# A change to a kernel

A Trainium2 kernel in raw Bass. Each change is traced through the code before it is run; then its result is given, and at the end why.

## The inputs

The reference program's inputs, by name, type and shape:

~~~text
L0_attn_hidden_states: float32 [4, 512, 1024]
L0_attn_Wq: float32 [1024, 1024]
L0_attn_Wk: float32 [1024, 1024]
L0_attn_Wv: float32 [1024, 1024]
L0_attn_Wo: float32 [1024, 1024]
L0_ffn_weight: float32 [1024, 1024]
L0_ffn_bias: float32 [1024]
L0_ffn_gate_w: float32 [8, 1024]
L0_ffn_in_channel_scale: float32 [8, 1024]
L0_ffn_out_channel_scale: float32 [8, 1024]
~~~

## The kernel

This version passes the check below. Parts that the changes do not touch are left out, as marked.

~~~python
from contextlib import ExitStack
import concourse.bass as bass
from concourse import mybir
F32 = mybir.dt.float32
F32R = mybir.dt.float32r
ALU = mybir.AluOpType
ACT = mybir.ActivationFunctionType
AX = mybir.AxisListType
P = 128
BATCH, SEQ, EMBED = 4, 512, 1024
KT = EMBED // P
QT = SEQ // P
HEADS, HEAD_DIM = 16, 64
PAIRS = HEADS // 2
EXPERTS = 8
# ... lines 16 to 22 stand in the diff
SCORE_BANKS = (((3, 0),), ((2, 0), (0, 384)), ((1, 0),))
PT_BANKS = (((0, 0),), ((1, 0), (3, 384)), ((2, 0),))
PT_WIDTH = (512, 512, 256)
P_COL = {3: 0, 2: 512, 0: 896, 1: 1024}
PT_COL = {0: 0, 1: 512, 3: 896, 2: 1024}
def raw(ap):
    return ap.bitcast(F32)
# ... lines 30 to 35 left out
ROUNDS = tuple((j, 0, QT) for j in range(BATCH))
def round_of(tile):
    return tile // QT
def ffn_block(nc, block, io, keep, xn, xn_store, z_store):
    with ExitStack() as ctx:
        def sb(name, shape, dt):
            return ctx.enter_context(nc.sbuf_tensor(name, shape, dt))
        def psum(name, shape, dt=F32):
            return ctx.enter_context(nc.psum_tensor(name, shape, dt))
        sem = keep["sem"]
        x_tiles, xn_full, xs_full = keep["x_tiles"], keep["xn_full"], keep["xs_full"]
# ... lines 47 to 52 left out
        logit_t = sb("ff_logit_t", [P, SEQ], F32)
# ... lines 54 to 57 left out
        route_t = sb("ff_route_t", [P, 2, SEQ], F32R)
        gate_raw = sb("ff_gate_raw", [P, KT, STRIP], F32)
        xs_hi = sb("ff_xs_hi", [P, KT, SEQ], F32R)
        xs_lo = sb("ff_xs_lo", [P, KT, SEQ], F32R)
        out_sc = sb("ff_out_sc", [P, 2, HALF], F32)
        z = keep["z"]
        w_rows = keep["w_stage"]
        chan_rows = z
        tr_ps = psum("ff_tr", [P, 2, 4, P])
# ... lines 67 to 73 stand in the diff
            return tr_ps[:, b, :, :]
        w_in = [sem(f"ff_w_in{t}") for t in range(KT)]
        bias_in, gate_in, chan_in_sem = sem("ff_bias_in"), sem("ff_gate_in"), [sem(f"ff_chan_in{c}") for c in range(2)]
        idents, ident_copies = sem("ff_idents"), sem("ff_ident_copies")
        signed = sem("ff_signed")
        chan_hi, chan_lo = sem("ff_chan_hi"), sem("ff_chan_lo")
# ... lines 80 to 85 stand in the diff
                                                       sem("ff_route_tr"), sem("ff_route_sb"))
        route_zero = sem("ff_route_zero")
        sc_mm, scaled, xs_h, xs_l, xs_free = sem("ff_sc_mm"), sem("ff_scaled"), sem("ff_xs_h"), [sem(f"ff_xs_l{i}") for i in range(2)], sem("ff_xs_free")
        z_mm, osc_mm, osc_sb, z_mul, z_add = sem("ff_z_mm"), sem("ff_osc_mm"), sem("ff_osc_sb"), sem("ff_z_mul"), keep["z_add"]
        z_out = keep["z_out"]
        ALL_SCALED = KT * len(ROUNDS)
        def weight_row(t):
# ... lines 93 to 98 stand in the diff
            return QT * ROUNDS[r][0] + ROUNDS[r][2]
        @block.sync
        def _(sp):
            def load(n):
                slot = X_SLOT[n]
                before = [i for i in range(n) if X_SLOT[i] == slot]
                if before:
                    sp.wait_ge(x_tr, 2 * (before[-1] + 1))
                sp.dma_start(x_tile[n], io["x"][n * P:(n + 1) * P, :]).then_inc(x_in[slot], 16)
            def load_rows(t):
                sp.dma_start(weight_row(t), io["weight_t"][t * P:(t + 1) * P, :]).then_inc(w_in[t], 16)
# ... lines 110 to 116 stand in the diff
                sp.wait_ge(z_add, n + 1)
                sp.dma_start(z_store[n * P:(n + 1) * P, :], z[:, n % 2, :]).then_inc(z_out[n % 2], 16)
            load(0)
            load(1)
            sp.dma_start(gate_raw[:].rearrange("p k e -> p (k e)"), io["gate_t"]).then_inc(gate_in, 16)
# ... lines 122 to 132 left out
            sp.dma_start(keep["bias"][:], io["bias"].rearrange("(a n) -> a n", a=1).to_broadcast([P, EMBED])).then_inc(bias_in, 16)
            for n in range(6, 10):
# ... lines 135 to 141 stand in the diff
                    load(n)
# ... lines 143 to 148 stand in the diff
                        rows = w_rows[:, m, :].rearrange("p (k n) -> p k n", k=KT)
                        sp.dma_start(rows, io[w].rearrange("(k p) n -> p k n", p=P)[:, :, 0:P]).then_inc(keep["w_in"][m], 16)
                if j == BATCH - 1:
# ... lines 152 to 159 left out
        def _(pe):
            def x_transposes(n):
# ... lines 162 to 170 stand in the diff
                        last = pe.transpose(x_bank(n, b)[:, k, :], x_tile[n][:, (4 * b + k) * P:(4 * b + k + 1) * P],
                                            keep["ident"][:])
                    last.then_inc(x_tr, 1)
            def gate(r, tiles=range(QT)):
                cols = slice(tiles[0] * P, (tiles[-1] + 1) * P)
                pe.wait_ge(x_full, 2 * (QT * r + tiles[-1] + 1))
                if r >= 1:
                    pe.wait_ge(route_sb, r)
                strips = P // STRIP
                for k in range(0, KT, strips):
                    for c in range(strips):
                        last = pe.matmul(small_ps[c * STRIP:(c + 1) * STRIP, cols], gate_raw[:, k + c, :],
                                         xn_full[:, k + c, cols], start=(k == 0), stop=(k == KT - strips))
                if tiles[-1] == QT - 1:
                    last.then_inc(gate_mm, 1)
            def gate_transposes(r):
                pe.wait_ge(gate_sb, r + 1)
                for t in range(QT):
                    last = pe.transpose(small_ps[:, t * P:(t + 1) * P], logit_t[:, t * P:(t + 1) * P], keep["ident"][:])
                last.then_inc(gate_tr, 1)
            def warm(count):
                for _ in range(count):
                    pe.matmul(osc_ps[:], keep["ident_r"][:], keep["ident_r"][:].unsqueeze(1).to_broadcast([P, QT, P]),
                              start=True, stop=True)
            def route_transposes(r):
                pe.wait_ge(route_ok, 2 * (r + 1))
                for t in range(ROUNDS[r][2] - ROUNDS[r][1]):
                    last = pe.transpose(small_ps[:, t * P:(t + 1) * P].bitcast(F32R), route4[:, t, :], keep["ident_r"][:])
                last.then_inc(route_tr, 1)
            def in_scale(r, k):
# ... lines 201 to 207 stand in the diff
                          keep["chan_in"][:, k * P:(k + 1) * P], route_t[:, ROUNDS[r][0] % 2, toks],
                          start=True, stop=True).then_inc(sc_mm, 1)
            def ffn(n, ks):
                j, t = divmod(n, QT)
# ... lines 212 to 219 stand in the diff
                        h = k // 4
                        if 2 * n + h >= 1:
                            pe.wait_ge(osc_sb, 2 * n + h)
                        pe.matmul(osc_ps[:], route_t[:, j % 2, tok], keep["chan_out"][:, h * HALF:(h + 1) * HALF],
# ... lines 224 to 231 stand in the diff
                                             keep["sign_t"][:, k, o * HALF:(o + 1) * HALF],
                                             start=(k == 0 and part is xs_hi), stop=(k == KT - 1 and part is xs_lo))
                    if t == QT - 1 and k < KT - 1:
# ... lines 235 to 261 stand in the diff
                if j >= 1:
                    for k in range(4):
                        in_scale(j, k + 4)
                        ffn(QT * j, (k,))
                    ffn(QT * j, range(4, 6))
# ... lines 267 to 284 stand in the diff
                    if more:
                        x_transposes(m + 2)
                    ffn(QT * j + 1, range(7, KT))
                    ffn(QT * j + 2, range(2))
# ... lines 289 to 307 stand in the diff
                act.wait_ge(w_in[t], 16)
                act.activation(keep["sign_t"][:, t, :], weight_row(t), ACT.Sign).then_inc(signed, 1)
            def ln_root(i, count):
                act.wait_ge(ln_var, i + 1)
                act.activation(ln[:, 1, 0:count], ln[:, 0, 0:count], ACT.Sqrt).then_inc(ln_sqrt, 1)
            def x_high(n):
                j, t = divmod(n, QT)
                tok = slice(t * P, (t + 1) * P)
                if j == 1 and t == 0:
                    act.wait_ge(signed, KT)
                if j >= 2 and t == 0:
                    act.wait_ge(xn_out[j % 2], 32)
                    act.wait_ge(gate_mm, j - 1)
                for b in range(2):
                    ks = slice(4 * b, 4 * b + 4)
                    act.wait_ge(x_tr, 2 * n + b + 1)
# ... lines 324 to 330 stand in the diff
            def chan_high(c):
                act.wait_ge(chan_in_sem[c], 16)
                act.activation(keep[("chan_in", "chan_out")[c]][:], chan_rows[:, c, :], ACT.Copy).then_inc(chan_hi, 1)
            def route_exp(r):
                count = ROUNDS[r][2] - ROUNDS[r][1]
                act.wait_ge(shifted, r + 1)
                act.activation(route_e[:, 0:count, :], route[:, 0:count, :], ACT.Exp).then_inc(expd, 1)
            def exp_table():
                act.activation(route_e[0:1, 0, 0:1], ln[0:1, 1, 0:1], ACT.Exp)
            def route_copy(r):
                toks = tokens(r)
                act.wait_ge(route_tr, r + 1)
                act.activation(route_t[:, ROUNDS[r][0] % 2, toks], small_ps[:, 0:toks.stop - toks.start], ACT.Copy)\
                   .then_inc(route_sb, 1)
            def xs_high(r, ks):
                j, toks = ROUNDS[r][0], tokens(r)
                for k in ks:
                    act.wait_ge(scaled, KT * r + k + 1)
                    if j >= 1:
                        if k < KT - 1:
# ... lines 351 to 398 stand in the diff
                    for w in range(3):
                        act.wait_ge(keep["w_in"][w], 16)
                        act.activation(keep["w_hi"][w][:].rearrange("p k n -> p (k n)"), w_rows[:, w, :], ACT.Copy)\
                           .then_inc(keep["w_high"], 1)
                if more:
                    x_high(m)
                if more:
                    ln_root(2 * j + 3, 2)
                out_scale(n + 1, 0)
                if more:
                    x_high(m + 1)
                out_scale(n + 1, 1)
                if more:
                    x_high(m + 2)
                out_scale(n + 2, 0)
                if more:
                    x_high(m + 3)
                if m + 4 < BATCH * QT:
                    ln_root(2 * j + 4, 2)
                if more:
                    gate_copy(j + 1)
                out_scale(n + 2, 1)
                if more:
                    route_exp(j + 1)
                out_scale(n + 3, 0)
                if more:
                    route_copy(j + 1)
                out_scale(n + 3, 1)
                if more:
                    xs_high(j + 1, range(4))
        @block.vector
        def _(dve):
            chain = [0]
            roots = [0]
            def then(ins):
                chain[0] += 1
                ins.then_inc(ln_a, 1)
                dve.wait_ge(ln_a, chain[0])
            def ln_tile(n, t, halves=range(2)):
                slot = X_SLOT[n + t]
                dve.wait_ge(x_in[slot], 16 * X_SLOT[:n + t + 1].count(slot))
                for h in halves:
                    last = dve.bn_stats(stats[:, t, h, :], x_tile[n + t][:, h * HALF:(h + 1) * HALF])
                return last
            def ln_moments(last, count):
                then(last)
                for t in range(count):
                    last = dve.bn_aggr(moments[:, t, :], stats[:, t, :, :])
                then(last)
                dve.tensor_scalar(ln[:, 0, 0:count], moments[:, 0:count, 1], LN_EPS, None, ALU.add).then_inc(ln_var, 1)
            def ln_stats(n, count):
                for t in range(count):
                    last = ln_tile(n, t)
                ln_moments(last, count)
            def ln_inverse(count):
                roots[0] += 1
                dve.wait_ge(ln_sqrt, roots[0])
                then(dve.reciprocal(ln[:, 2, 0:count], ln[:, 1, 0:count]))
                then(dve.tensor_tensor(ln[:, 3, 0:count], ln[:, 2, 0:count], ln[:, 2, 0:count], ALU.mult))
                then(dve.tensor_tensor(ln[:, 4, 0:count], ln[:, 3, 0:count], ln[:, 0, 0:count], ALU.mult))
                then(dve.tensor_scalar(ln[:, 5, 0:count], ln[:, 4, 0:count], -0.5, 1.5, ALU.mult, ALU.add))
                then(dve.tensor_tensor(ln[:, 6, 0:count], ln[:, 2, 0:count], ln[:, 5, 0:count], ALU.mult))
            def ln_apply(n, t):
                dve.tensor_scalar(x_tile[n + t], x_tile[n + t], moments[:, t, 0:1], ln[:, 6, t:t + 1],
                                  ALU.subtract, ALU.mult).then_inc(normed, 1)
            def ln_finish(n, count):
                ln_inverse(count)
                for t in range(count):
                    ln_apply(n, t)
            def layer_norm(n):
                ln_stats(n, 2)
                ln_finish(n, 2)
            def x_low(n):
                j, t = divmod(n, QT)
                tok = slice(t * P, (t + 1) * P)
# ... lines 474 to 481 stand in the diff
                wide = [P, count, EXPERTS]
                dve.wait_ge(gate_tr, r + 1)
                terms = small_ps[:].rearrange("p (t c e) -> p t e c", t=QT, e=STRIP)[:, 0:count, 0:EXPERTS]
                then(dve.tensor_reduce(rt, terms, AX.X, ALU.add))
                then(dve.tensor_reduce(rm[:, 0, :], rt, AX.X, ALU.max))
                dve.tensor_tensor(rt, rt, rm[:, 0, :].unsqueeze(2).to_broadcast(wide), ALU.subtract).then_inc(shifted, 1)
                dve.wait_ge(expd, r + 1)
                then(dve.tensor_reduce(rm[:, 1, :], re, AX.X, ALU.add))
                then(dve.reciprocal(rm[:, 2, :], rm[:, 1, :]))
                then(dve.tensor_tensor(rt, re, rm[:, 2, :].unsqueeze(2).to_broadcast(wide), ALU.mult))
                if r >= 1:
                    dve.wait_ge(route_tr, r)
                else:
                    dve.wait_ge(route_zero, 1)
                dve.tensor_copy(route4[:, 0:count, 0:EXPERTS], rt)
                then(dve.tensor_copy(route4[:, 0:count, 64:64 + EXPERTS], rt))
                for c in (32, 96):
                    dve.tensor_tensor(route4[:, 0:count, c:c + EXPERTS], rt, raw(route4[:, 0:count, 0:EXPERTS]),
                                      ALU.subtract).then_inc(route_ok, 1)
            def scale(r, ks):
# ... lines 502 to 510 stand in the diff
                table = keep[("chan_in", "chan_out")[c]]
                dve.wait_ge(chan_hi, c + 1)
                dve.tensor_tensor(table[64:P, :], chan_rows[64:P, c, :], raw(table[64:P, :]), ALU.subtract).then_inc(chan_lo, 1)
            def z_scale(n):
                dve.wait_ge(z_mm, n + 1)
                dve.wait_ge(osc_sb, 2 * n + 2)
                if n >= 2:
                    dve.wait_ge(z_out[n % 2], 16 * (n // 2))
                dve.tensor_tensor(z[:, n % 2, :].rearrange("p (a b) -> p a b", a=2), z_ps[n % 2][:], out_sc[:],
                                  ALU.mult).then_inc(z_mul, 1)
            dve.wait_ge(idents, 2)
# ... lines 522 to 532 stand in the diff
            ln_tile(4, 0, (0,))
            scale(0, range(3, 4))
            ln_tile(4, 0, (1,))
            scale(0, range(4, 5))
            ln_tile(4, 1, (0,))
            scale(0, range(5, 6))
# ... lines 539 to 564 stand in the diff
                    x_low(m + 3)
                if m + 4 < BATCH * QT:
                    layer_norm(m + 4)
                if more:
                    router(j + 1)
                z_scale(n + 2)
                if more:
                    scale(j + 1, range(4))
                z_scale(n + 3)
        @block.gpsimd
        def _(pool):
            def xs_low(r, ks):
# ... lines 577 to 583 stand in the diff
                pool.tensor_tensor(z[:, n % 2, :], z[:, n % 2, :], keep["bias"][:], ALU.add).then_inc(z_add, 1)
            pool.memset(keep["ident"][:], 0.0).then_inc(idents, 1)
# ... lines 586 to 588 left out
            pool.memset(raw(route4[:]), 0.0).then_inc(route_zero, 1)
# ... lines 590 to 597 left out
            for j in range(1, BATCH):
# ... lines 599 to 601 left out
                for t in range(3):
                    z_bias(n + t)
                    if j == BATCH - 1:
                        pool.wait_ge(keep["w_high"], t + 1)
                        pool.tensor_tensor(keep["w_lo"][t][:].rearrange("p k n -> p (k n)"), w_rows[:, t, :],
                                           raw(keep["w_hi"][t][:]).rearrange("p k n -> p (k n)"), ALU.subtract)\
                            .then_inc(keep["w_ready"][t], 1)
                if j + 1 < BATCH:
# ... lines 610 to 612 left out
def attention_block(nc, block, io, keep, xn, xn_store, z_store, att_store, out):
    with ExitStack() as ctx:
        def sb(name, shape, dt):
            return ctx.enter_context(nc.sbuf_tensor(name, shape, dt))
        def psum(name, shape):
            return ctx.enter_context(nc.psum_tensor(name, shape, F32))
        sem = keep["sem"]
# ... lines 620 to 622 left out
        turning = sb("at_turning", [P, 2, 2, SEQ], F32)
        swapped = [turning[:, 0, c, :] for c in range(2)]
        turned = [turning[:, 1, c, :] for c in range(2)]
        with ExitStack() as loop_only:
            def lsb(name, shape, dt):
                return loop_only.enter_context(nc.sbuf_tensor(name, shape, dt))
            rotated = [lsb(f"at_rotated{c}", [P, SEQ], F32) for c in range(2)]
            v_t = lsb("at_v_t", [P, SEQ], F32)
            qk = lsb("at_qk", [P, 2, 6, SEQ], F32R)
# ... lines 632 to 639 left out
            low_half = lsb("at_low_half", [P, SEQ], F32)
            att_t = [lsb(f"at_att_t{p}", [P, SEQ], F32) for p in range(2)]
            causal = lsb("at_causal", [P, SEQ], F32)
        sum_b = sb("at_sum_b", [P, 2, EMBED], F32)
        wo_sum = [[sb(f"at_wo_sum{t}_{part}", [P, QT, HALF], F32R) for part in ("hi", "lo")] for t in range(4)]
        a22 = sb("at_a22", [P, 2, HALF], F32R)
        partial = sb("at_partial", [P, 3, HALF], F32)
        wo_raw = keep["w_stage"]
        wo_part = [[xn[k // 4][part][:].rearrange("p k n -> p (k n)")[:, (k % 4) * EMBED:(k % 4 + 1) * EMBED]
                    for part in (PHI, PLO)] for k in range(KT)]
# ... lines 650 to 655 left out
        proj_ps = [psum(f"at_proj{i}", [P, SEQ]) for i in range(2)]
        score_ps = [psum(f"at_score{i}", [P, SEQ]) for i in range(3)]
# ... lines 658 to 695 left out
        ROUNDS_W = (TILES - PLAIN) // 2
# ... lines 697 to 740 left out
        def _(sp):
# ... lines 742 to 756 left out
            for b in range(2):
                sp.wait_ge(projected, 3 * (2 * PAIRS - 2 + b) + 3)
                for part in (PHI, PLO):
                    sp.dma_start(raw(xn[b][part][:]), xn_store[b, :, part, :, :]).then_inc(xn_in, 16)
# ... lines 761 to 775 left out
            def load_att(n):
# ... lines 777 to 790 left out
                tok = slice((n % QT) * P, (n % QT + 1) * P)
# ... lines 792 to 1075 left out
        def _(act):
            def weights_high(idx, m):
# ... lines 1078 to 1080 left out
                act.activation(w_hi[m][:], w_raw[m], ACT.Copy).then_inc(w_high, 1)
# ... lines 1082 to 1094 left out
            def v_copy(s):
# ... lines 1096 to 1098 left out
                act.activation(v_t[:], proj_ps[0][:], ACT.Copy).then_inc(v_copied, 1)
            def v_hi(a, parity):
# ... lines 1101 to 1103 left out
                act.activation(v_hl[parity][:, :, 0:4:3, :], proj_ps[1][:].rearrange("p (t h d) -> p t h d", t=QT, h=2),
                               ACT.Copy).then_inc(v_high, 1)
# ... lines 1106 to 1116 left out
            def pt_hi_parts(n, h, uses=(0, 1, 2)):
                for u in uses:
# ... lines 1119 to 1121 left out
                    act.activation(pt_hi[h][:, 512 * u:512 * u + PT_WIDTH[u]], pt_ps[u % 2][:, 0:PT_WIDTH[u]],
                                   ACT.Copy).then_inc(pt_high, 1)
            def copy_low_half(n, h):
# ... lines 1125 to 1127 left out
                act.activation(low_half[pair_rows[h], :], out_ps[pair_rows[1 - h], :], ACT.Copy).then_inc(half_copied, 1)
            def wo_hi(k):
                act.wait_ge(wo_in[k % 3], 16 * (k // 3 + 1))
                act.wait_ge(projected, 3 * (STEPS - 1 + k // 4))
                act.activation(wo_part[k][PHI], wo_raw[:, k % 3, :], ACT.Copy).then_inc(wo_high, 1)
            def att_hi(n, p):
# ... lines 1134 to 1138 left out
                act.activation(w_hi[p][:].rearrange("p k n -> p (k n)"), att_raw[:, p, :], ACT.Copy).then_inc(att_high, 1)
# ... lines 1140 to 1218 left out
            def sums_high(k, pair):
                for count, (t, half, o) in enumerate((((T1, 0, 1), (T2, 1, 1)), ((T3, 0, 0), (T4, 1, 0)))[pair]):
                    act.wait_ge(wo_sums, 4 * k + 2 * pair + count + 1)
                    act.activation(wo_sum[t][PHI][:, k, :], wo_rows[k % 2][:, half, o * HALF:(o + 1) * HALF],
                                   ACT.Copy).then_inc(wo_sum_high, 1)
            def op_hi(q, op):
# ... lines 1225 to 1238 left out
                act.activation(flat(operand(op)[PHI]), source, ACT.Copy).then_inc(op_high, 1)
            def part_copy(q, which):
# ... lines 1241 to 1243 left out
                act.activation(partial[:, which, :], banks[q % 2][(0, 0, 2)[which]][:], ACT.Copy).then_inc(partial_ok, 1)
# ... lines 1245 to 1268 left out
            for q in range(ROUNDS_W):
                n = PLAIN + 2 * q
                more = q + 1 < ROUNDS_W
# ... lines 1272 to 1292 left out
        def _(dve):
# ... lines 1294 to 1310 left out
            def v_low(a, parity):
                dve.wait_ge(v_high, a + 1)
                dve.tensor_tensor(v_hl[parity][:, :, 1:3, :], proj_ps[1][:].rearrange("p (t h d) -> p t h d", t=QT, h=2),
                                  raw(v_hl[parity][:, :, 0:4:3, :]), ALU.subtract).then_inc(v_ready, 1)
# ... lines 1315 to 1325 left out
            def normalise(n, h):
# ... lines 1327 to 1329 left out
                for t in (1, 0, 2, 3):
                    part = prob[h][:, P_COL[t]:P_COL[t] + (t + 1) * P]
                    last = dve.tensor_scalar(part, part, inv_sum[h][:, t:t + 1], None, ALU.mult)
                last.then_inc(normed, 1)
            def pt_low_parts(n, h, uses=(0, 1, 2)):
                for u in uses:
                    dve.wait_ge(pt_high, 3 * n + u + 1)
                    cols = slice(512 * u, 512 * u + PT_WIDTH[u])
                    dve.tensor_tensor(pt_lo[h][:, cols], pt_ps[u % 2][:, 0:PT_WIDTH[u]], raw(pt_hi[h][:, cols]),
                                      ALU.subtract).then_inc(pt_ready, 1)
# ... lines 1340 to 1368 left out
            dve.wait_ge(keep["z_add"], BATCH * QT)
            for p in range(2):
                dve.memset(raw(k_l0[p][0][HEAD_DIM:P, :]), 0.0).then_inc(zeroed, 1)
                dve.memset(raw(k_l0[p][1][0:HEAD_DIM, :]), 0.0).then_inc(zeroed, 1)
            def wo_lo(k):
                dve.wait_ge(wo_high, k + 1)
                dve.tensor_tensor(wo_part[k][PLO], wo_raw[:, k % 3, :], raw(wo_part[k][PHI]), ALU.subtract).then_inc(wo_low_dve, 1)
# ... lines 1376 to 1393 left out
            def gate(n, p):
                dve.wait_ge(y_mm, n + 1)
                dve.wait_ge(silu_done, n + 1)
                for o in range(2):
                    cols = slice(o * HALF, (o + 1) * HALF)
                    dve.tensor_tensor(z_tile[:, p, cols], y_ps[p][o][:], z_tile[:, p, cols], ALU.mult).then_inc(y_mul, 1)
                dve.wait_ge(y_mul, 2 * n + 2)
                wait_x(dve, n)
                dve.tensor_tensor(x_tile(n), x_tile(n), z_tile[:, p, :], ALU.add).then_inc(y_add, 1)
            def sums(k, part):
# ... lines 1404 to 1406 left out
                if part == 0:
                    dve.tensor_tensor(b12, b12, b11, ALU.subtract).then_inc(wo_sums, 1)
                    dve.wait_ge(wo_sums, 4 * k + 1)
                    dve.tensor_tensor(b22, b22, b12, ALU.subtract).then_inc(wo_sums, 1)
                else:
                    dve.wait_ge(wo_sums, 4 * k + 2)
                    dve.tensor_tensor(b11, b22, b11, ALU.subtract).then_inc(wo_sums, 1)
                    dve.tensor_tensor(b21, b21, b22, ALU.subtract).then_inc(wo_sums, 1)
            def att_lo(n, p):
                dve.wait_ge(att_high, n + 1)
                dve.tensor_tensor(w_lo[p][:].rearrange("p k n -> p (k n)"), att_raw[:, p, :],
                                  raw(w_hi[p][:]).rearrange("p k n -> p (k n)"), ALU.subtract).then_inc(att_split_dve, 1)
            def sums_low(k, pair):
                for count, (t, half, o) in enumerate((((T1, 0, 1), (T2, 1, 1)), ((T3, 0, 0), (T4, 1, 0)))[pair]):
                    dve.wait_ge(wo_sum_high, 4 * k + 2 * pair + count + 1)
                    dve.tensor_tensor(wo_sum[t][PLO][:, k, :], wo_rows[k % 2][:, half, o * HALF:(o + 1) * HALF],
                                      raw(wo_sum[t][PHI][:, k, :]), ALU.subtract).then_inc(sum_low_dve, 1)
            def row_sums(q, part):
# ... lines 1425 to 1433 left out
                if part == 0:
                    dve.tensor_tensor(s1, a21, a22_raw, ALU.add).then_inc(att_sums, 1)
                    dve.wait_ge(att_sums, 4 * q + 1)
                    dve.tensor_tensor(s2, s1, a11, ALU.subtract).then_inc(att_sums, 1)
                else:
                    dve.wait_ge(att_sums, 4 * q + 2)
                    dve.tensor_tensor(s4, a12, s2, ALU.subtract).then_inc(att_sums, 1)
                    dve.tensor_tensor(s3, a11, a21, ALU.subtract).then_inc(att_sums, 1)
            def op_low(q, op):
                dve.wait_ge(op_high, high_count(q, op))
                hi, lo = operand(op)
                dve.tensor_tensor(flat(lo), att_sum[:, SUM_ORDER.index(op), :], raw(flat(hi)), ALU.subtract).then_inc(op_low_dve, 1)
            def row_low(q, op):
                dve.wait_ge(op_high, high_count(q, op))
                hi, lo = operand(op)
                dve.tensor_tensor(flat(lo), att_rows(q, op), raw(flat(hi)), ALU.subtract).then_inc(row_low_dve, 1)
            def block_sum(q, which):
                dve.wait_ge(product_done, 7 * q + (6, 4, 5)[which])
                dve.wait_ge(partial_ok, 3 * q + (1, 3, 2)[which])
                part = partial[:, which, :]
                dve.tensor_tensor(part, banks[q % 2][(1, 2, 0)[which]][:], part, ALU.add).then_inc(block_read, 1)
            def block_out(q, which, p, o, last):
# ... lines 1456 to 1464 left out
                ins = dve.tensor_tensor(x, x, z, ALU.add)
# ... lines 1466 to 1532 left out
            for q in range(ROUNDS_W):
                more = q + 1 < ROUNDS_W
# ... lines 1535 to 1565 left out
        def _(pool):
# ... lines 1567 to 1573 left out
            def weights_low(idx, m):
                pool.wait_ge(w_high, 3 * idx + m + 1)
                pool.tensor_tensor(w_lo[m][:], w_raw[m], raw(w_hi[m][:]), ALU.subtract).then_inc(w_ready[m], 1)
            def wo_lo(k):
                pool.wait_ge(wo_high, k + 1)
                pool.tensor_tensor(wo_part[k][PLO], wo_raw[:, k % 3, :], raw(wo_part[k][PHI]), ALU.subtract).then_inc(wo_low_pool, 1)
            def att_lo(n, p):
                pool.wait_ge(att_high, n + 1)
                pool.tensor_tensor(w_lo[p][:].rearrange("p k n -> p (k n)"), att_raw[:, p, :],
                                   raw(w_hi[p][:]).rearrange("p k n -> p (k n)"), ALU.subtract).then_inc(att_split, 1)
# ... lines 1584 to 1600 left out
            pool.wait_ge(keep["z_add"], BATCH * QT)
# ... lines 1602 to 1620 left out
def build(nc, x, wq, wk, wv, wo, weight_t, bias, gate_t, in_scale, out_scale, rope, out):
# ... lines 1622 to 1626 left out
    with ExitStack() as whole:
        def sb(ctx, name, shape, dt):
            return ctx.enter_context(nc.sbuf_tensor(name, shape, dt))
        def sem(name):
            return whole.enter_context(nc.semaphore(name))
        block = whole.enter_context(nc.Block())
        keep = {"sem": sem, "ident": sb(whole, "ident", [P, P], F32), "ident_r": sb(whole, "ident_r", [P, P], F32R),}
        with ExitStack() as with_xn:
# ... lines 1635 to 1637 left out
                keep["xn_full"] = sb(early, "xn_full", [P, KT, SEQ], F32)
                keep["x_tiles"] = sb(early, "x_tiles", [P, 3, EMBED], F32)
                keep["xs_full"] = sb(early, "xs_full", [P, 2, SEQ], F32)
# ... lines 1641 to 1647 left out
            xn = [[sb(with_xn, f"xn0_{part}", [P, KT, SEQ], F32R) for part in ("hi", "lo")]]
# ... lines 1649 to 1652 left out
                keep["sign_t"] = sb(with_ffn, "sign_t", [P, KT, EMBED], F32R)
                keep["chan_in"] = sb(with_ffn, "chan_in", [P, EMBED], F32R)
                keep["chan_out"] = sb(with_ffn, "chan_out", [P, EMBED], F32R)
# ... lines 1656 to 1675 left out
    elif name in ('L0_ffn_in_channel_scale', 'L0_ffn_out_channel_scale'):
# ... lines 1677 to 1698 left out
~~~

## The check

Each version is built for the chip and then run in the instruction-level simulator with its race detector on. The run must end, and the outputs must be finite and agree with the reference within bounds. A version can fail by a data race, a semaphore race, a deadlock, NaN or inf, wrong values, a read of memory that it has not written, or a refusal by the build. The simulator fills memory that was never written with NaN and refuses most reads of bytes that still belong to an earlier tile.

## Change 1, to the kernel above

~~~diff
--- before.py
+++ after.py
@@ -16,7 +16,7 @@
 HALF = EMBED // 2
 LN_EPS = 1e-5
 STEPS = 2 * 2 * PAIRS
-WARM = (6, 2, 4)
+WARM = (10, 6, 2, 7, 2)
 MASK = -1.0e9 / 8.0
 FAR = 3.0e38
 PHI, PLO = 0, 1
@@ -67,7 +67,7 @@
         small_ps = psum("ff_small", [P, SEQ])
         z_ps = [psum(f"ff_z_ps{i}", [P, 2, HALF]) for i in range(2)]
         osc_ps = psum("ff_osc_ps", [P, HALF])
-        X_BANKS = {1: 1, 2: 0, 3: 1}
+        X_BANKS = {1: 1, 2: 0}
         def x_bank(n, b):
             if n in X_BANKS:
                 return z_ps[X_BANKS[n]][:, b, :].rearrange("p (k n) -> p k n", k=4)
@@ -80,6 +80,7 @@
         x_in = [sem(f"ff_x_in{i}") for i in range(6)]
         ln_a, ln_var, ln_sqrt, normed = sem("ff_ln_a"), sem("ff_ln_var"), sem("ff_ln_sqrt"), sem("ff_normed")
         x_tr, x_full, x_lo = sem("ff_x_tr"), sem("ff_x_full"), sem("ff_x_lo")
+        first_hi, first_lo = sem("ff_first_hi"), sem("ff_first_lo")
         xn_out = [sem(f"ff_xn_out{i}") for i in range(2)]
         gate_mm, gate_sb, gate_tr = sem("ff_gate_mm"), sem("ff_gate_sb"), sem("ff_gate_tr")
         shifted, expd, route_ok, route_tr, route_sb = (sem("ff_shifted"), sem("ff_expd"), sem("ff_route_ok"),
@@ -93,6 +94,12 @@
             return keep["weight_rows"][:, t, :]
         def wait_xs_low(engine, r, k):
             engine.wait_ge(xs_l[k % 2], (KT * r + k) // 2 + 1)
+        def xs_buffer(r, k):
+            if r == 0 and k % 4 >= 2:
+                return z[:, 1, (k % 2) * SEQ:(k % 2 + 1) * SEQ]
+            return xs_full[:, k % 2, :]
+        def low_count(n, b):
+            return 2 * (n - QT) + b + 1
         def tokens(r):
             return slice(ROUNDS[r][1] * P, ROUNDS[r][2] * P)
         def tiles_in(r):
@@ -110,7 +117,10 @@
             def load_table(c):
                 sp.dma_start(chan_rows[:, c, :], (io["in_scale"], io["out_scale"])[c]).then_inc(chan_in_sem[c], 16)
             def store_xn(j):
-                sp.wait_ge(x_lo, 8 * (j + 1))
+                if j == 0:
+                    sp.wait_ge(first_lo, QT)
+                else:
+                    sp.wait_ge(x_lo, 8 * j)
                 sp.dma_start(xn_store[j, :, 0, :, :], raw(xn[j][PHI][:])).then_inc(xn_out[j], 16)
                 sp.dma_start(xn_store[j, :, 1, :, :], raw(xn[j][PLO][:])).then_inc(xn_out[j], 16)
             def store_z(n):
@@ -135,7 +145,7 @@
                 load(n)
             sp.sem_inc(keep["xn_ok"], 2 * PAIRS)
             for j in range(BATCH):
-                if j < 2:
+                if j == 1:
                     store_xn(j)
                 store_z(QT * j)
                 for n in ((10,), (14,), (), ())[j]:
@@ -143,6 +153,8 @@
                 store_z(QT * j + 1)
                 for n in ((11, 12, 13), (15,), (), ())[j]:
                     load(n)
+                if j == 0:
+                    store_xn(j)
                 if j == 2:
                     sp.wait_ge(x_tr, 2 * BATCH * QT)
                     for m, w in enumerate(("wq", "wk", "wv")):
@@ -162,9 +174,11 @@
                 pe.wait_ge(normed, n + 1)
                 for b in range(2):
                     if n == 3:
-                        pe.wait_ge(x_lo, b + 1)
-                    elif n >= QT:
-                        pe.wait_ge(x_lo, 2 * (n - 1) + b + 1)
+                        pe.wait_ge(x_full, b + 1)
+                    elif QT <= n <= 2 * QT:
+                        pe.wait_ge(x_full, 2 * (n - 1) + b + 1)
+                    elif n > 2 * QT:
+                        pe.wait_ge(x_lo, low_count(n - 1, b))
                     if n >= QT and n % QT == 0:
                         pe.wait_ge(scaled, KT * (n // QT))
                     for k in range(4):
@@ -201,7 +215,9 @@
                 toks = tokens(r)
                 if k == 0:
                     pe.wait_ge(route_sb, r + 1)
-                    pe.wait_ge(x_lo, 2 * tiles_in(r))
+                    pe.wait_ge(x_full, 2 * tiles_in(r))
+                    if r >= 2:
+                        pe.wait_ge(x_lo, low_count(tiles_in(r) - 1, 1))
                 if KT * r + k >= 2:
                     pe.wait_ge(scaled, KT * r + k - 1)
                 pe.matmul(tr_ps[:, k % 2, :, :].rearrange("p a b -> p (a b)")[:, 0:toks.stop - toks.start],
@@ -212,8 +228,8 @@
                 r = round_of(n)
                 tok = slice(t * P, (t + 1) * P)
                 for k in ks:
-                    if k == 0 and n < 2:
-                        pe.wait_ge(x_lo, (6, 8)[n])
+                    if k == 0 and n == 1:
+                        pe.wait_ge(x_full, 4)
                     elif k == 0:
                         pe.wait_ge(z_mul, n - 1)
                     if k % 4 == 0:
@@ -224,8 +240,6 @@
                                   start=True, stop=True).then_inc(osc_mm, 1)
                     if t == ROUNDS[r][1]:
                         wait_xs_low(pe, r, k)
-                    if n == 0:
-                        pe.wait_ge(signed, k + 1)
                     for part in (xs_hi, xs_lo):
                         for o in range(2):
                             last = pe.matmul(z_ps[n % 2][:, o, :], part[:, k, tok],
@@ -235,27 +249,50 @@
                         last.then_inc(xs_free, 1)
                 if ks[-1] == KT - 1:
                     last.then_inc(z_mm, 1)
+            def first_part(k, part):
+                for o in range(2):
+                    last = pe.matmul(z_ps[0][:, o, :], part[:, k, 0:P], keep["sign_t"][:, k, o * HALF:(o + 1) * HALF],
+                                     start=(k == 0 and part is xs_hi), stop=(k == KT - 1 and part is xs_lo))
+                return last
+            def first_tile():
+                pe.wait_ge(x_full, 6)
+                for k in range(KT + 1):
+                    if k % 4 == 0 and k < KT:
+                        h = k // 4
+                        if h == 1:
+                            pe.wait_ge(osc_sb, 1)
+                        pe.matmul(osc_ps[:], route_t[:, 0, 0:P], keep["chan_out"][:, h * HALF:(h + 1) * HALF],
+                                  start=True, stop=True).then_inc(osc_mm, 1)
+                    if k < KT:
+                        pe.wait_ge(xs_h, k + 1)
+                        pe.wait_ge(signed, k + 1)
+                        first_part(k, xs_hi)
+                    if k + 3 < KT:
+                        in_scale(0, k + 3)
+                    if k >= 1:
+                        wait_xs_low(pe, 0, k - 1)
+                        last = first_part(k - 1, xs_lo)
+                last.then_inc(z_mm, 1)
             pe.wait_ge(ident_copies, 1)
+            warm(WARM[0])
             x_transposes(0)
             x_transposes(1)
-            warm(WARM[0])
+            pe.wait_ge(gate_in, 16)
+            gate(0, (0, 1))
+            warm(WARM[1])
             x_transposes(2)
             x_transposes(3)
-            pe.wait_ge(gate_in, 16)
-            gate(0, (0, 1))
             gate(0, (2, 3))
-            warm(WARM[1])
+            warm(WARM[2])
             gate_transposes(0)
-            warm(WARM[2])
+            warm(WARM[3])
             route_transposes(0)
+            warm(WARM[4])
             pe.wait_ge(chan_lo, 1)
-            for k in range(4):
+            for k in range(3):
                 in_scale(0, k)
             pe.wait_ge(chan_lo, 2)
-            for k in range(KT):
-                ffn(0, (k,))
-                if k + 4 < KT:
-                    in_scale(0, k + 4)
+            first_tile()
             for j in range(BATCH):
                 more = j + 1 < BATCH
                 m = QT * (j + 1)
@@ -267,18 +304,27 @@
                     if more:
                         x_transposes(m)
                     ffn(QT * j, range(6, KT))
-                ffn(QT * j + 1, range(2))
                 if j == 0:
-                    x_transposes(m)
-                    ffn(QT * j + 1, range(2, 4))
-                    x_transposes(m + 1)
-                    ffn(QT * j + 1, range(4, KT))
-                    ffn(QT * j + 2, range(1))
-                    x_transposes(m + 2)
-                    ffn(QT * j + 2, range(1, 4))
-                    x_transposes(m + 3)
-                    ffn(QT * j + 2, range(4, 5))
+                    ffn(1, range(4))
+                    x_transposes(4)
+                    ffn(1, range(4, KT))
+                    x_transposes(5)
+                    ffn(2, range(4))
+                    x_transposes(6)
+                    ffn(2, range(4, 6))
+                    x_transposes(7)
+                    ffn(2, range(6, KT))
+                    ffn(3, range(2))
+                    gate(1)
+                    ffn(3, range(2, 4))
+                    gate_transposes(1)
+                    ffn(3, range(4, 7))
+                    route_transposes(1)
+                    ffn(3, range(7, KT))
+                    for k in range(4):
+                        in_scale(1, k)
                 else:
+                    ffn(QT * j + 1, range(2))
                     if more:
                         x_transposes(m + 1)
                     ffn(QT * j + 1, range(2, 7))
@@ -289,19 +335,19 @@
                     if more:
                         x_transposes(m + 3)
                     ffn(QT * j + 2, range(2, 5))
-                if more:
-                    gate(j + 1)
-                ffn(QT * j + 2, range(5, 7))
-                if more:
-                    gate_transposes(j + 1)
-                ffn(QT * j + 2, range(7, KT))
-                ffn(QT * j + 3, range(4))
-                if more:
-                    route_transposes(j + 1)
-                for k in range(4, KT):
-                    ffn(QT * j + 3, (k,))
                     if more:
-                        in_scale(j + 1, k - 4)
+                        gate(j + 1)
+                    ffn(QT * j + 2, range(5, 7))
+                    if more:
+                        gate_transposes(j + 1)
+                    ffn(QT * j + 2, range(7, KT))
+                    ffn(QT * j + 3, range(4))
+                    if more:
+                        route_transposes(j + 1)
+                    for k in range(4, KT):
+                        ffn(QT * j + 3, (k,))
+                        if more:
+                            in_scale(j + 1, k - 4)
         @block.scalar
         def _(act):
             def sign(t):
@@ -324,7 +370,18 @@
                     act.activation(xn[j % 2][PHI][:, ks, tok], x_bank(n, b), ACT.Copy)
                     if j >= 1 and t == 0:
                         act.wait_ge(scaled, KT * j)
+                    if j == 1:
+                        act.wait_ge(first_lo, t + 1)
                     act.activation(xn_full[:, ks, tok], x_bank(n, b), ACT.Copy).then_inc(x_full, 1)
+            def x_copy(n):
+                tok = slice(n * P, (n + 1) * P)
+                for b in range(2):
+                    act.wait_ge(x_tr, 2 * n + b + 1)
+                    act.activation(xn_full[:, 4 * b:4 * b + 4, tok], x_bank(n, b), ACT.Copy).then_inc(x_full, 1)
+            def first_high(n):
+                tok = slice(n * P, (n + 1) * P)
+                act.wait_ge(x_full, 2 * n + 2)
+                act.activation(xn[0][PHI][:, :, tok], xn_full[:, :, tok], ACT.Copy).then_inc(first_hi, 1)
             def gate_copy(r):
                 act.wait_ge(gate_mm, r + 1)
                 act.activation(logit_t[:], small_ps[:], ACT.Copy).then_inc(gate_sb, 1)
@@ -351,48 +408,66 @@
                             act.wait_ge(xs_free, (KT - 1) * (j - 1) + k + 1)
                         else:
                             act.wait_ge(z_mm, QT * j)
-                    act.activation(xs_hi[:, k, toks], xs_full[:, k % 2, toks], ACT.Copy).then_inc(xs_h, 1)
+                    act.activation(xs_hi[:, k, toks], xs_buffer(r, k)[:, toks], ACT.Copy).then_inc(xs_h, 1)
             def out_scale(n, h):
                 act.wait_ge(osc_mm, 2 * n + h + 1)
                 if n >= 1 and h == 0:
                     act.wait_ge(z_mul, n)
                 act.activation(out_sc[:, h, :], osc_ps[:], ACT.Copy).then_inc(osc_sb, 1)
             ln_root(0, 2)
+            x_copy(0)
+            x_copy(1)
             sign(0)
+            ln_root(1, 2)
             chan_high(0)
-            x_high(0)
-            ln_root(1, 2)
-            x_high(1)
             sign(1)
-            x_high(2)
-            x_high(3)
+            x_copy(2)
+            x_copy(3)
             exp_table()
             gate_copy(0)
+            sign(2)
+            route_exp(0)
             chan_high(1)
-            route_exp(0)
-            sign(2)
+            route_copy(0)
             sign(3)
-            route_copy(0)
             xs_high(0, range(2))
             sign(4)
-            sign(5)
             xs_high(0, range(2, 3))
             out_scale(0, 0)
+            sign(5)
             xs_high(0, range(3, 4))
             sign(6)
             xs_high(0, range(4, 5))
             sign(7)
             xs_high(0, range(5, KT))
+            out_scale(0, 1)
             ln_root(2, 2)
-            out_scale(0, 1)
-            for j in range(BATCH):
+            first_high(2)
+            first_high(3)
+            out_scale(1, 0)
+            x_high(4)
+            out_scale(1, 1)
+            ln_root(3, 2)
+            x_high(5)
+            out_scale(2, 0)
+            x_high(6)
+            out_scale(2, 1)
+            x_high(7)
+            exp_table()
+            gate_copy(1)
+            out_scale(3, 0)
+            route_exp(1)
+            route_copy(1)
+            out_scale(3, 1)
+            xs_high(1, range(4))
+            ln_root(4, 2)
+            for j in range(1, BATCH):
                 more = j + 1 < BATCH
                 n = QT * j
                 m = n + QT
-                if j >= 1:
-                    out_scale(n, 0)
-                    xs_high(j, range(4, KT))
-                    out_scale(n, 1)
+                out_scale(n, 0)
+                xs_high(j, range(4, KT))
+                out_scale(n, 1)
                 if not more:
                     act.wait_ge(scaled, ALL_SCALED)
                     act.wait_ge(x_tr, 2 * BATCH * QT)
@@ -474,8 +549,19 @@
                 for b in range(2):
                     dve.wait_ge(x_full, 2 * n + b + 1)
                     ks = slice(4 * b, 4 * b + 4)
-                    dve.tensor_tensor(xn[j % 2][PLO][:, ks, tok], x_bank(n, b), raw(xn[j % 2][PHI][:, ks, tok]),
+                    whole = xn_full[:, ks, tok] if j == 1 else x_bank(n, b)
+                    dve.tensor_tensor(xn[j % 2][PLO][:, ks, tok], whole, raw(xn[j % 2][PHI][:, ks, tok]),
                                       ALU.subtract).then_inc(x_lo, 1)
+            def first_high(n):
+                tok = slice(n * P, (n + 1) * P)
+                dve.wait_ge(x_full, 2 * n + 2)
+                then(dve.tensor_copy(xn[0][PHI][:, :, tok], xn_full[:, :, tok]))
+            def first_low(n):
+                tok = slice(n * P, (n + 1) * P)
+                if n >= 2:
+                    dve.wait_ge(first_hi, n - 1)
+                dve.tensor_tensor(xn[0][PLO][:, :, tok], xn_full[:, :, tok], raw(xn[0][PHI][:, :, tok]),
+                                  ALU.subtract).then_inc(first_lo, 1)
             def router(r):
                 count = ROUNDS[r][2] - ROUNDS[r][1]
                 rt, re, rm = route[:, 0:count, :], route_e[:, 0:count, :], route_m[:, :, 0:count]
@@ -502,9 +588,11 @@
                 toks = tokens(r)
                 for k in ks:
                     dve.wait_ge(sc_mm, KT * r + k + 1)
-                    if KT * r + k >= 2:
+                    if r == 0 and k >= 4:
+                        wait_xs_low(dve, 0, k - 4)
+                    elif r >= 1:
                         wait_xs_low(dve, r, k - 2) if k >= 2 else wait_xs_low(dve, r - 1, KT + k - 2)
-                    dve.tensor_tensor(xs_full[:, k % 2, toks],
+                    dve.tensor_tensor(xs_buffer(r, k)[:, toks],
                                       tr_ps[:, k % 2, :, :].rearrange("p a b -> p (a b)")[:, 0:toks.stop - toks.start],
                                       xn_full[:, k, toks], ALU.mult).then_inc(scaled, 1)
             def chan_low(c):
@@ -522,11 +610,10 @@
             dve.tensor_copy(keep["ident_r"][:], keep["ident"][:]).then_inc(ident_copies, 1)
             layer_norm(0)
             layer_norm(2)
-            x_low(1)
-            x_low(0)
-            x_low(2)
-            x_low(3)
             chan_low(0)
+            first_high(0)
+            first_low(0)
+            first_high(1)
             router(0)
             chan_low(1)
             scale(0, range(3))
@@ -539,26 +626,37 @@
             last = ln_tile(4, 1, (1,))
             scale(0, range(6, KT))
             ln_moments(last, 2)
+            first_low(1)
+            z_scale(0)
             ln_finish(4, 2)
             ln_stats(6, 2)
-            z_scale(0)
-            for j in range(BATCH):
+            x_low(4)
+            ln_finish(6, 2)
+            z_scale(1)
+            first_low(2)
+            x_low(5)
+            first_low(3)
+            x_low(6)
+            x_low(7)
+            z_scale(2)
+            router(1)
+            scale(1, range(4))
+            ln_stats(8, 2)
+            z_scale(3)
+            for j in range(1, BATCH):
                 more = j + 1 < BATCH
                 n = QT * j
                 m = n + QT
-                if j == 0:
+                scale(j, range(4, KT))
+                if j == 1:
+                    ln_finish(m, 2)
+                if more:
+                    ln_stats(m + 2, 2)
                     x_low(m)
+                z_scale(n)
+                if more:
                     ln_finish(m + 2, 2)
                     x_low(m + 1)
-                else:
-                    scale(j, range(4, KT))
-                    if more:
-                        ln_stats(m + 2, 2)
-                        x_low(m)
-                    z_scale(n)
-                    if more:
-                        ln_finish(m + 2, 2)
-                        x_low(m + 1)
                 z_scale(n + 1)
                 if more:
                     x_low(m + 2)
@@ -577,7 +675,7 @@
                 toks = tokens(r)
                 for k in ks:
                     pool.wait_ge(xs_h, KT * r + k + 1)
-                    pool.tensor_tensor(xs_lo[:, k, toks], xs_full[:, k % 2, toks], raw(xs_hi[:, k, toks]), ALU.subtract)\
+                    pool.tensor_tensor(xs_lo[:, k, toks], xs_buffer(r, k)[:, toks], raw(xs_hi[:, k, toks]), ALU.subtract)\
                         .then_inc(xs_l[k % 2], 1)
             def z_bias(n):
                 pool.wait_ge(z_mul, n + 1)
~~~

### Trace

1. Hunks in order.
 - `WARM`: five entries. `X_BANKS`: tile 3 moves from `z_ps[1]` to `tr_ps`. New semaphores `first_hi`, `first_lo`.
 - `xs_buffer`: round 0, k = 2, 3, 6, 7 go to `z[:, 1]`. `low_count` numbers `x_lo` from tile 4.
 - SP: `store_xn(0)` waits `first_lo` 4 and moves behind loads 11 to 13; `store_xn(1)` waits `x_lo` 8.
 - PE: new waits in `x_transposes`, `in_scale`, `ffn`; new `first_tile`; new order for j = 0.
 - ACT: `x_copy`, `first_high`, a `first_lo` wait in `x_high`, unrolled j = 0.
 - DVE: `x_low` for j = 1 reads `xn_full`; `first_high`, `first_low`; new `scale` waits; unrolled j = 0.
 - Pool: `xs_low` reads `xs_buffer`.

2. PSUM in the opening. Tile 0 uses `tr_ps`, tile 1 `z_ps[1]`, tile 2 `z_ps[0]`, tile 3 `tr_ps`. Can tile 3 overwrite tile 0 unread? PE waits `x_full, b + 1`, raised by `x_copy(0)` after its read of bank b, and `x_copy` is now the only reader. `in_scale(0, 0)` waits `x_full` 8, past tile 3. `first_tile` waits 6 before `z_ps[0]`; `ffn(1)` waits 4 before `z_ps[1]`.

3. Tiles 4 to 8. For n = 4 the waits are `x_full` 7 and 8 plus `scaled` 8. For n = 5 they are 9 and 10, raised by the second ACT read of tile 4's bank; ACT is strict FIFO, so the earlier PHI read is also finished. DVE no longer reads these banks, since j = 1 takes `xn_full`. For n = 8 the waits are 15 and 16 plus `scaled` 16. For n = 9, `low_count(8, 0)` = 9, the first increment of tile 8 after eight for tiles 4 to 7. `in_scale(2, 0)` waits `low_count(11, 1)` = 16, which is right.

4. `xn_full` lifetime. `x_high(4)` overwrites tile 0's columns after `scaled` 8 and `first_lo` 1. Tiles 5, 6, 7 wait `first_lo` 2, 3, 4. `gate(0)` lies before `scaled` through the routing chain; ACT's `first_high(2)` and `(3)` are covered by `first_lo` 3 and 4, since `first_low(2)` and `(3)` wait `first_hi` 1 and 2. Are tiles 4 to 7 read by `x_low` before `x_high(8)` rewrites them? `x_high(8)` waits `scaled` 16, and DVE issues `scale(1, ...)` after `x_low(7)` in its FIFO. Closed.

5. `xn[0]`. PHI of tiles 0 and 1 is written on DVE under `then(...)`, so the same-engine read in `first_low` has its semaphore; the Trainium skill's Vector page says such a read needs one. Tiles 2 and 3 come from ACT; `first_low(2)` waits `first_hi` 1, `first_low(3)` waits 2. SP waits `first_lo` 4, covering everything. `x_high(8)` waits `xn_out[0]` 32. `store_xn(1)` at `x_lo` 8 covers tiles 4 to 7.

6. `z[:, 1]` as scratch. It first holds `chan_rows[:, 1]`. `chan_high(1)` reads it; `chan_low(1)` waits `chan_hi` 2. `scale(0, 2)` writes it after `sc_mm` 3, and `in_scale(0, 2)` waits `scaled` 1, raised behind `chan_low(1)` on DVE. So both readers finished. k = 6 waits `xs_l[0]` 2 - 1: `wait_xs_low(0, 2)` is `xs_l[0] >= 2`, Pool's k = 2. k = 7 waits `xs_l[1] >= 2`, k = 3. k = 4 and 5 wait for 0 and 1 in `xs_full`. Correction: the k = 6 threshold is plainly 2, with nothing subtracted. `scale(1, 0)` waits `xs_l[0] >= 4`, `scale(1, 1)` waits `xs_l[1] >= 4`. Does `z_scale(1)` overwrite k = 6, 7 early? It waits `z_mm` 2, and PE waited `xs_l` 4 on both parities in `first_tile`. Sizes: two 512-column halves fill 1024.

7. `first_tile`. k = 0 issues hi(0) with start, then `in_scale(0, 3)`; k = 1 issues hi(1), `in_scale(0, 4)`, lo(0); k = 4 waits `osc_sb` 1, issues the second `osc` product and `in_scale(0, 7)`; k = 8 issues lo(7) with stop. `start` falls once per bank, so no partial sum loses its bits. `osc_mm` gains 2, `z_mm` 1. `signed` is waited through 8, covering later tiles. `in_scale(0, 4)` waits `scaled` 3 before reusing `tr_ps[0]`.

8. Opening progress. ACT: `ln_root(0)`, two copies, `sign(0)`, `ln_root(1)`, `chan_high(0)`. DVE's `layer_norm(2)` gets `ln_sqrt` 2, then `chan_low(0)` gets `chan_hi` 1. Router 0 gets `expd` before `chan_high(1)` is needed. `xs_high(0, 3)` needs `in_scale(0, 3)`, which needs `xs_h` 1 and `signed` 1. `xs_high(0, 5..7)` need products issued at k = 2, 3, 4, requiring `xs_h` 3, 4, 5 and `osc_sb` 1. No cycle.

9. Middle progress. `ln_finish(4)` follows `z_scale(0)`, which needs `osc_sb` 2, before `ln_root(2)` on ACT. PE transposes 4 then; `x_high(4)` follows. `ln_root(3)` follows `out_scale(1, 1)`, supplied by `ffn(1, 4)`. `z_scale(1)` needs `osc_sb` 4, already issued. `x_high(6)` needs `first_lo` 3, after `z_scale(1)`. `x_high(7)` needs `first_lo` 4, behind `x_low(5)` alone. `gate(1)` needs `x_full` 16; `out_scale(3, 0)` needs `z_mul` 3, whose `z_out[0]` comes from SP's first store. `route_transposes(1)` follows `ffn(3, 4)`, fed by `osc_sb` 7. `xs_high(1, 0..3)` precede `ln_root(4)`, and `scale(1, 3)` needs only `xs_h` 10. Pool's order for round 1 is left out, but `scale(1, ...)` still sits between `z_scale(2)` and `z_scale(3)`.

10. SP. Does late `store_xn(0)` starve anyone? `store_z(0)` and `store_z(1)` precede it, feeding `z_scale(2)` and `(3)`. Its `first_lo` 4 needs nothing later on SP. The slot table is left out.

11. LayerNorm counts. Variances: tiles 0, 2, 4, 6, 8 give 5 before the loop; 10 and 12 in j = 1; 14 in j = 2: 8. Roots 0 to 4 precede the loop, then 5, 6, 7: 8. `moments` for tile 8 stays untouched until `ln_finish(8)`.

12. Second `exp_table()`. It writes `route_e[0, 0, 0]` after `x_high(7)` waited `first_lo` 4, behind router 0 on DVE. Its source `ln[:, 1]` was written by root 3, completion of which DVE observed before tile 6 was normalised. DVE's `tensor_copy` into F32R is of the same kind as the one for `ident_r`; lo subtracts whatever hi holds.

13. Weighing. No fault survives. The riskiest access is scratch use of `z[:, 1]`, closed by the `scaled` 1 wait in front and `z_mm` 2 behind. The remaining doubt lies in Pool order and aliasing in unseen lines. The forecast is a pass.

Verdict before the run: it passes the check (chance of passing: 86 in 100).

### Result

The version passed the check. It also gave the right result on a Trainium2 chip.

## Why change 1 passed

A near version deadlocked:

~~~text
DeadlockException: Deadlock detected!
simulate(): machine quiescent with 60 timeline(s) still parked — deadlock:
  core 0 I-1274: parked on SemWait { wait: SyncWait { sync_type: semaphore, id: 164, ant_name: Some("ff_z_mul"), wait_mode: sem_ge_imm, wait_value: Some(3), wait_reg: None }, receive_overhead_ns: 8 }
  core 0 I-1705: parked on SemWait { wait: SyncWait { sync_type: semaphore, id: 150, ant_name: Some("ff_expd"), wait_mode: sem_ge_imm, wait_value: Some(2), wait_reg: None }, receive_overhead_ns: 7 }
[cut]
~~~

From that version to this one:

~~~diff
--- before.py
+++ after.py
@@ -454,5 +454,5 @@
             out_scale(2, 1)
             x_high(7)
-            ln_root(4, 2)
+            exp_table()
             gate_copy(1)
             out_scale(3, 0)
@@ -461,4 +461,5 @@
             out_scale(3, 1)
             xs_high(1, range(4))
+            ln_root(4, 2)
             for j in range(1, BATCH):
                 more = j + 1 < BATCH
@@ -638,8 +639,8 @@
             x_low(6)
             x_low(7)
-            layer_norm(8)
+            z_scale(2)
             router(1)
-            z_scale(2)
             scale(1, range(4))
+            ln_stats(8, 2)
             z_scale(3)
             for j in range(1, BATCH):
@@ -648,4 +649,6 @@
                 m = n + QT
                 scale(j, range(4, KT))
+                if j == 1:
+                    ln_finish(m, 2)
                 if more:
                     ln_stats(m + 2, 2)
~~~

The place where this change could most easily break is the new order around tile 2's output scaling and round 1's routing. ACT issues `gate_copy(1)`, then `out_scale(3, 0)`, then `route_exp(1)`. By the code, `out_scale(3, 0)` runs `act.wait_ge(z_mul, n)`, so it needs `ff_z_mul` at 3, which `z_scale(2)` raises on DVE. `router(1)` waits for `ff_expd` at 2, which `route_exp(1)` raises.

The near version put `router(1)` ahead of `z_scale(2)`. DVE then waited for `route_exp(1)`, which stood behind `out_scale(3, 0)`, and that waited for the `z_scale(2)` queued behind `router(1)`. The message is cut after two of its 60 parked timelines, and those two are these waits: `ff_z_mul` 3 (I-1274) and `ff_expd` 2 (I-1705). It names no engines; the code supplies those.

Here `z_scale(2)` stands before `router(1)`. Its own needs are met earlier. `z_mm` 3 comes from `ffn(2, range(6, KT))`, ahead of `gate(1)`. `osc_sb` 6 comes from `out_scale(2, 1)`, ahead of `x_high(7)`. `z_out[0]` 16 comes from the store of tile 0.

The rule comes from the code and the skill pages: each engine's stream is in order, so a wait blocks everything behind it.

The trace in hindsight. The forecast was right. Step 9 walked the deciding stretch and noted that `out_scale(3, 0)` "needs `z_mul` 3". It never stated that `router(1)` needs `expd` 2 from behind that wait, or that `z_scale(2)` must therefore precede `router(1)`; the real risk was only partly closed.

Step 6: "`xs_l[0]` 2 - 1" is false; the threshold is 2, as the step itself corrects. Step 9: "`scale(1, 3)` needs only `xs_h` 10" is false. It waits for `sc_mm` 12 and `xs_l[1]` 5; `xs_h` 10 is what Pool's subtract behind the latter needs.

Pool order, the slot table and aliasing rested on left-out lines. The run shows that they do not break this version under the check.

To carry over. When a software pipeline is unrolled or reordered over in-order engines, pair each wait with the instruction that raises it and check both queues for a crossing, here `z_scale(2)` before `router(1)` against `out_scale(3, 0)` before `route_exp(1)`.
